# A change to a kernel

A Trainium2 kernel in Tile for eight cores. Each change is traced through the code before it is run; then its result is given, and at the end why.

## The reference

~~~python
import numpy as np
import jax
import jax.numpy as jnp
def _softmax(x, axis=-1):
    return jax.nn.softmax(x, axis=axis)
def _gelu(x):
    return jax.nn.gelu(x, approximate=True)
def _silu(x):
    return jax.nn.silu(x)
def _sigmoid(x):
    return jax.nn.sigmoid(x)
def _layernorm(x, axis=-1, eps=1e-05):
    m = jnp.mean(x, axis=axis, keepdims=True)
    v = jnp.var(x, axis=axis, keepdims=True)
    return (x - m) / jnp.sqrt(v + eps)
def _scatter_add(tgt, idx, src, axis=0):
    return tgt.at[idx].add(src)
def _segment_sum(src, seg, n):
    return jax.ops.segment_sum(src, seg, n)
kernel_name = 'mk_seq_postln_d1_jaxref_r8_450cb3'
def setup_float32(seed: int=0):
    np.random.seed(seed)
    _w = jnp.asarray
    def _L0_attn_setup():
        import jax, jax.numpy as jnp
        import numpy as np
        import math
        EMBED_DIM = 128
        NUM_HEADS = 16
        HEAD_DIM = EMBED_DIM // NUM_HEADS
        key = jax.random.key(0)
        ks = jax.random.split(key, 5)
        B, S, D = (2, 256, EMBED_DIM)
        s = 1.0 / math.sqrt(D)
        x = jax.random.normal(ks[0], (B, S, D), dtype=jnp.float32)
        W_qkv = jax.random.normal(ks[1], (3 * D, D), dtype=jnp.float32) * s
        b_qkv = jax.random.normal(ks[2], (3 * D,), dtype=jnp.float32) * 0.01
        W_out = jax.random.normal(ks[3], (D, D), dtype=jnp.float32) * s
        b_out = jax.random.normal(ks[4], (D,), dtype=jnp.float32) * 0.01
        return {'x': x, 'W_qkv': W_qkv, 'b_qkv': b_qkv, 'W_out': W_out, 'b_out': b_out}
    _L0_attn_in = _L0_attn_setup()
    def _L0_ffn_setup():
        import jax, jax.numpy as jnp
        import numpy as np
        TOP_K = 8
        key = jax.random.key(0)
        ks = jax.random.split(key, 6)
        B, S, D, F, E = (2, 128, 128, 64, 64)
        x = jax.random.normal(ks[0], (B, S, D), dtype=jnp.float32)
        centroids = jax.random.normal(ks[1], (E, D), dtype=jnp.float32) * 0.05
        expert_biases = jnp.zeros((E,), dtype=jnp.float32)
        Ws_up = jax.random.normal(ks[2], (D, F), dtype=jnp.float32) / np.sqrt(D)
        Ws_down = jax.random.normal(ks[3], (F, D), dtype=jnp.float32) / np.sqrt(F)
        W_up = jax.random.normal(ks[4], (E, D, F), dtype=jnp.float32) / np.sqrt(D)
        W_down = jax.random.normal(ks[5], (E, F, D), dtype=jnp.float32) / np.sqrt(F)
        return {'x': x, 'centroids': centroids, 'expert_biases': expert_biases, 'Ws_up': Ws_up, 'Ws_down': Ws_down, 'W_up': W_up, 'W_down': W_down}
    _L0_ffn_in = _L0_ffn_setup()
    _d = {'L0_attn_x': _L0_attn_in['x'], 'L0_attn_W_qkv': _L0_attn_in['W_qkv'], 'L0_attn_b_qkv': _L0_attn_in['b_qkv'], 'L0_attn_W_out': _L0_attn_in['W_out'], 'L0_attn_b_out': _L0_attn_in['b_out'], 'L0_ffn_centroids': _L0_ffn_in['centroids'], 'L0_ffn_expert_biases': _L0_ffn_in['expert_biases'], 'L0_ffn_Ws_up': _L0_ffn_in['Ws_up'], 'L0_ffn_Ws_down': _L0_ffn_in['Ws_down'], 'L0_ffn_W_up': _L0_ffn_in['W_up'], 'L0_ffn_W_down': _L0_ffn_in['W_down']}
    _x0 = _d['L0_attn_x']
    _d['L0_attn_x'] = jax.random.normal(jax.random.fold_in(jax.random.key(0), 1), (4, 1024, 128), dtype=_x0.dtype)
    del _x0
    return _d
def reference_float32(L0_attn_x, L0_attn_W_qkv, L0_attn_b_qkv, L0_attn_W_out, L0_attn_b_out, L0_ffn_centroids, L0_ffn_expert_biases, L0_ffn_Ws_up, L0_ffn_Ws_down, L0_ffn_W_up, L0_ffn_W_down):
    def _L0_attn_ref(x, W_qkv, b_qkv, W_out, b_out):
        import jax, jax.numpy as jnp
        import numpy as np
        import math
        EMBED_DIM = 128
        NUM_HEADS = 16
        HEAD_DIM = EMBED_DIM // NUM_HEADS
        B, S, D = x.shape
        H, Hd = (NUM_HEADS, HEAD_DIM)
        slopes = jnp.power(2.0, 8.0 * jnp.arange(0, -H, -1, dtype=jnp.float32) / H)
        qkv = x @ W_qkv.T + b_qkv
        qkv = qkv.reshape(B, S, 3, H, Hd).transpose(2, 0, 3, 1, 4)
        q, k, v = (qkv[0], qkv[1], qkv[2])
        scores = jnp.einsum('bhqd,bhkd->bhqk', q, k) / math.sqrt(Hd)
        pos = jnp.arange(S)
        rel = jnp.abs(pos[None, :] - pos[:, None]).astype(jnp.float32)
        bias = -slopes[:, None, None] * rel
        probs = jax.nn.softmax(scores + bias[None], axis=-1)
        out = jnp.einsum('bhqk,bhkd->bhqd', probs, v)
        out = out.transpose(0, 2, 1, 3).reshape(B, S, D)
        return out @ W_out.T + b_out
    def _L0_ffn_ref(x, centroids, expert_biases, Ws_up, Ws_down, W_up, W_down):
        import jax, jax.numpy as jnp
        import numpy as np
        TOP_K = 8
        B, S, D = x.shape
        E = centroids.shape[0]
        T = B * S
        xf = x.reshape(T, D)
        shared = jax.nn.silu(xf @ Ws_up) @ Ws_down
        aff = xf @ centroids.T
        biased = aff + expert_biases
        _, idx = jax.lax.top_k(biased, TOP_K)
        sel = jnp.take_along_axis(aff, idx, axis=1)
        w = jax.nn.sigmoid(sel)
        w = w / (jnp.sum(w, axis=-1, keepdims=True) + 1e-08)
        cw = jnp.zeros((T, E), dtype=x.dtype).at[jnp.arange(T)[:, None], idx].add(w)
        h = jax.nn.silu(jnp.einsum('td,edf->etf', xf, W_up))
        y = jnp.einsum('etf,efd->etd', h, W_down)
        routed = jnp.einsum('etd,te->td', y, cw)
        return (shared + routed).reshape(B, S, D)
    x = L0_attn_x
    x = _layernorm(x + _L0_attn_ref(x, L0_attn_W_qkv, L0_attn_b_qkv, L0_attn_W_out, L0_attn_b_out), axis=-1)
    x = _layernorm(x + _L0_ffn_ref(x, L0_ffn_centroids, L0_ffn_expert_biases, L0_ffn_Ws_up, L0_ffn_Ws_down, L0_ffn_W_up, L0_ffn_W_down), axis=-1)
    return x
_drawn_inputs = setup_float32
def setup_float32(seed=0):
    import zlib
    import numpy as np
    out = dict(_drawn_inputs(seed))
    spreads = {'L0_ffn_expert_biases': (0.0, 0.1)}
    factors = {}
    for name, (base, spread) in spreads.items():
        noise = np.random.default_rng([zlib.crc32(name.encode()), seed]).standard_normal(out[name].shape)
        drawn = base * np.exp(spread * noise) if base else spread * noise
        out[name] = jnp.asarray(drawn.astype(out[name].dtype))
    for name, factor in factors.items():
        out[name] = (out[name] * factor).astype(out[name].dtype)
    return out
def setup_inputs():
    return {k: jnp.asarray(v).astype(jnp.bfloat16) for k, v in setup_float32(0).items()}
def reference(**inputs):
    out = reference_float32(**{k: v.astype(jnp.float32) for k, v in inputs.items()})
    return jax.tree.map(lambda v: v.astype(jnp.bfloat16), out)
~~~

## The kernel

This version passes the check below. Parts that the changes do not touch are left out, as marked.

~~~python
from collections import deque
from itertools import chain
import numpy as np
import ml_dtypes
import concourse.bass as bass
import concourse.tile as tile
from concourse import mybir
from concourse.masks import make_identity
BF = mybir.dt.bfloat16
F32 = mybir.dt.float32
ACTF = mybir.ActivationFunctionType
ALU = mybir.AluOpType
AX = mybir.AxisListType
ET = mybir.EngineType
S = 1024
H = 16
E = 64
NQ = 512
GROUPS = [(0, 256), (256, 128), (384, 128)]
NA = 384
MOE_ORDER = {ET.PE, ET.Activation, ET.DVE}
KD = 9
KF = 21
RT8 = float(np.sqrt(8.0))
SHIFT = 16.0
SMAX = 96.0
RDEN_HI = float(np.exp(8.0 + SHIFT))
DEN_HI = float(np.exp(80.0))
DIST = [(SMAX + 8.0 + 24.0) * 2.0 ** (0.5 * h) for h in range(H)]
NB = 6
TORD = (3, 2, 1, 0)
def input_shard_spec():
    return {"L0_attn_x": (("core_a", "core_b"), None, None)}
def _bf(a):
    return np.asarray(a, dtype=np.float32).astype(ml_dtypes.bfloat16)
def _tables():
    slopes = 2.0 ** (-0.5 * np.arange(H))
    ct = np.zeros((128, 3, 4), np.float32)
    tabs = np.zeros((128, S + NQ + 2 * NB), np.float32)
    u = np.arange(S)
    halves = (((u // 128) * 128).astype(np.float32), (u % 128).astype(np.float32))
    k = np.arange(128)
    d = np.abs(k[:, None] - k[None, :])
    mask = np.zeros((128, H, 128), np.float32)
    for h in range(H):
        t, g = divmod(h, 4)
        b = 32 * g
        v = slopes[h] * np.sqrt(8.0)
        mask[:, h, :] = np.exp(-slopes[h] * d)
        if h < NB:
            tabs[b:b + 8, S + NQ + NB * t + h] = 1.0
        ct[b + 8, 0, t] = 1.0
        ct[b + 8, 1:3, t] = float(_bf(-SHIFT * np.sqrt(8.0)))
        for i in range(3):
            p = float(_bf(v))
            v -= p
            for j in range(2):
# ... lines 58 to 63 left out
    for core in range(8):
        if core % 2 == 0:
            pt[core, :, :128] = np.eye(128)
        else:
            pt[core, :, 128:] = np.eye(128)[:, ::-1]
    return ct, _bf(tabs), _bf(mask), _bf(pt)
def _segments(q0, q1, hp):
    segs = []
    dist = max(DIST[hp], DIST[hp + 1])
    for kb in range(8):
# ... lines 74 to 78 left out
        for p, q in zip(cuts, cuts[1:]):
            kind = "m" if q <= 128 * kb else ("p" if p >= 128 * kb + 128 else "d")
            segs.append((kb, p, q, kind))
    return segs
def _units(segs, width=512):
    total = sum(b - a for _, a, b, _ in segs)
    width = -(-total // (-(-total // width)))
    units, cur, used = [], [], 0
    for kb, a, b, kind in segs:
        while a < b:
            n = min(width - used, b - a)
            if n > 0:
# ... lines 91 to 96 left out
    if cur:
        units.append((cur, used))
    return units
def kernel(tc, ins, outs):
    nc = tc.nc
# ... lines 102 to 110 left out
    slope_d = nc.inline_tensor(
        np.concatenate([np.tile(slopes[None, :], (128, 1)), ((rows >= 0) & (rows < KD)).astype(np.float32)], axis=1), name="slope_tab"
# ... lines 113 to 116 left out
    cw_d = [nc.dram_tensor(f"cw_scratch{g}", [2, 32, n], BF) for g, (_, n) in enumerate(GROUPS[:-1])]
    with (
        tc.sbuf_pool(name="const", bufs=1) as cst,
        tc.sbuf_pool(name="work", bufs=2) as wk,
        tc.psum_pool(name="psS", bufs=3) as psS,
        tc.psum_pool(name="psO", bufs=1) as psO,
        tc.psum_pool(name="psM", bufs=1) as psM,
    ):
        def st(shape, dt, name):
            return cst.tile(shape, dt, name=name)
        xs = st([128, 8, 128], BF, "xs")
        pt = st([128, 256], BF, "pt")
        wq = st([128, 3, 128], BF, "wq")
        idb = st([128, 128], BF, "idb")
        ctab = st([128, 3, 4], F32, "ctab")
        tabs = st([128, S + NQ + 2 * NB], BF, "tabs")
# ... lines 133 to 144 left out
        bq = ins["L0_attn_b_qkv"]
        make_identity(nc, idb[:])
        nc.scalar.dma_start(out=wq[:], in_=ins["L0_attn_W_qkv"].rearrange("(a p) d -> p a d", p=128))
        nc.scalar.dma_start(out=xs[:, 0:4, :], in_=x[0, 0:512].rearrange("(b p) d -> p b d", p=128))
# ... lines 149 to 162 left out
        nc.sync.dma_start(out=wsd[:], in_=ins["L0_ffn_Ws_down"][:, :])
        nc.sync.dma_start(out=wu[:], in_=ins["L0_ffn_W_up"].rearrange("e d f -> d e f"))
        nc.sync.dma_start(out=wd[:], in_=ins["L0_ffn_W_down"].rearrange("(i two) f d -> (two f) i d", two=2))
        wpad = st([128, 2, 4, 128], BF, "wpad")
        nc.vector.memset(wpad[:], 0.0)
        nc.vector.memset(idpad[:], 0.0)
        nc.vector.tensor_copy(
            idpad[:].rearrange("p t (g m) -> p (t g) m", m=32)[:, :, 0:8], idb[:].rearrange("p (h m) -> p h m", m=8)
        )
        vaug = st([128, 8, H, 32], BF, "vaug")
        nc.gpsimd.memset(vaug[:, 0:4], 1.0)
        nc.gpsimd.memset(vaug[:, 4:8], 1.0)
        nhalf = st([128, 4], F32, "nhalf")
        nc.gpsimd.memset(nhalf[:], -0.5)
        onev = st([128, 1], BF, "onev")
        nc.gpsimd.memset(onev[:], 1.0)
        attT2 = st([128, 1, 128], BF, "attT2")
        okn = st([NB, 1], BF, "okn")
        dens = st([128, 2, 4, H, 1], F32, "dens")
        lim = st([1, 128], F32, "lim")
        nc.gpsimd.memset(lim[:, 64:128], RDEN_HI)
        onef = st([128, 1], F32, "onef")
        nc.gpsimd.memset(onef[:], 1.0)
        flagi = st([1, 1], mybir.dt.int32, "flagi")
        sqq = st([128, 2, NQ], BF, "sqq")
        sqk = st([128, 2, S], BF, "sqk")
        warm = st([1, 8], F32, "warm")
        nc.vector.memset(warm[:], 0.0)
        idf = st([128, 128], F32, "idf")
        pf = st([128, 128], F32, "pf")
        cvec = st([128, 3, 4], F32, "cvec")
        xT = st([128, S], BF, "xT")
        qT = st([128, 2, 4, NQ], BF, "qT")
        kT = st([128, 4, S], BF, "kT")
        wvo = st([128, 2, 128], BF, "wvo")
        x1 = st([128, 4, 128], F32, "x1")
        x1T = st([128, NQ], F32, "x1T")
        x1b = st([128, NQ], BF, "x1b")
        cwT = st([64, NQ], BF, "cwT")
        res = st([128, 4, 128], BF, "res")
        sel = st([64, E, 64], BF, "sel")
        cenT = st([128, 64], F32, "cenT")
        biasb = st([128, 128], F32, "biasb")
        cwb = [st([128, 32, n], BF, f"cwb{g}") for g, (_, n) in enumerate(GROUPS[:-1])]
        at = [st([128, n // 128, H, 8], BF, f"at{g}") for g, (_, n) in enumerate(GROUPS)]
        osb_all = st([128, 4, NQ], F32, "osb")
        osb = [osb_all[:, :, c0:c0 + n] for c0, n in GROUPS]
        def s_tile(name):
            return psS.tile([128, 2, 512], F32, name=name, tag="S")
        sus = []
        for g, (c0, n) in enumerate(GROUPS):
            for t in TORD:
                ua = _units(_segments(c0, c0 + n, 4 * t))
                ub = _units(_segments(c0, c0 + n, 4 * t + 2))
                m = max(len(ua), len(ub))
                for i in range(m):
                    sus.append((g, t, [u[i] if i < len(u) else None for u in (ua, ub)], i == 0, i == m - 1))
        first = {}
        lastu = {}
        for i, (g, t, us, _, _) in enumerate(sus):
            for hh in range(2):
                if us[hh] is not None:
                    lastu[(g, t, hh)] = i
        def scores(i):
            g, t, us, _, _ = sus[i]
            tiles = []
            work = [[], []]
            for hh in range(2):
                if us[hh] is None:
                    tiles.append(None)
                    continue
                sp = s_tile("sp")
                tiles.append(sp)
                for kb, a, b, kind, off in us[hh][0]:
                    for e in range(2):
                        work[hh].append((sp[:, e, off:off + b - a], 32 * (2 * hh + e), kb, a, b, kind))
            for j in range(0, max(len(w) for w in work), 2):
                for hh in range(2):
                    for o, r0, kb, a, b, kind in work[hh][j:j + 2]:
                        kk = KD if kind == "d" else KF
                        nc.tensor.matmul(
                            o, lhsT=kT[r0:r0 + kk, t, kb * 128:(kb + 1) * 128],
                            rhs=qT[r0:r0 + kk, 1 if kind == "m" else 0, t, a:b],
                            start=True, stop=True,
                        )
            return tiles
        def exps(i, tiles):
            g, t, us, _, _ = sus[i]
            ps = []
            for hh in range(2):
                if us[hh] is None:
                    ps.append(None)
                    continue
                unit, used = us[hh]
                p = wk.tile([128, 2, 512], BF, name="p", tag="p", bufs=8)
                nc.scalar.activation(p[:, :, 0:used], tiles[hh][:, :, 0:used], ACTF.Exp, scale=float(1.0 / RT8))
                ps.append(p)
            return ps
        def masks(i, ps):
            g, t, us, _, _ = sus[i]
            for hh in range(2):
                if us[hh] is None:
                    continue
                hp = 4 * t + 2 * hh
                p = ps[hh]
                for kb, a, b, kind, off in us[hh][0]:
                    if kind == "d":
                        m0 = a - 128 * kb
                        nc.vector.tensor_mul(
                            p[:, :, off:off + b - a], p[:, :, off:off + b - a], mask[:, hp:hp + 2, m0:m0 + b - a]
                        )
        def exact_attention():
            dist = wk.tile([128, 1920], F32, name="dist", tag="dist", bufs=1)
            nc.sync.dma_start(out=dist[:], in_=dist_d[:, :])
            slope = wk.tile([128, H + 4], F32, name="slope", tag="slope", bufs=1)
            nc.sync.dma_start(out=slope[:], in_=slope_d[:, :])
            osx = wk.tile([32, H, 128], F32, name="osx", tag="osx", bufs=1)
            with tc.For_i(0, 4) as jj:
                with tc.For_i(0, 4) as t, tc.For_i(0, 4) as gi:
                    qm = wk.tile([128, 128], BF, name="xqm", tag="xqm", bufs=1)
# ... lines 283 to 286 left out
                    vt = wk.tile([128, 8, 32], BF, name="xvt", tag="xvt", bufs=1)
                    nc.vector.tensor_copy(vt[:], vaug[:, :, bass.ds(t * 4 + gi, 1), :].rearrange("p k o m -> p k (o m)"))
                    sp = s_tile("xs")
                    for a in range(2):
                        nc.tensor.matmul(
                            sp[:, a, :], lhsT=qm[:], rhs=kT[:, bass.ds(t, 1), a * 512:(a + 1) * 512].rearrange("p o k -> p (o k)"),
                            start=True, stop=True,
                        )
                    sb = wk.tile([128, 2, 512], F32, name="xsb", tag="xsb", bufs=1)
# ... lines 296 to 299 left out
                    mx = wk.tile([128, 1], F32, name="xmx", tag="xmx")
                    nc.vector.tensor_reduce(mx[:], sb[:].rearrange("p a n -> p (a n)"), axis=AX.X, op=ALU.max)
                    nc.vector.tensor_scalar(mx[:], mx[:], -1.0 / RT8, None, op0=ALU.mult)
                    p = wk.tile([128, 2, 512], BF, name="p", tag="p", bufs=8)
                    nc.scalar.activation(p[:], sb[:], ACTF.Exp, bias=mx[:], scale=1.0 / RT8)
                    tp = psS.tile([128, 8, 128], BF, name="xtp", tag="S")
                    pk = p[:].rearrange("p a (k n) -> p (a k) n", n=128)
                    for kb in range(8):
                        nc.tensor.transpose(tp[:, kb, :], pk[:, kb, :], idb[:])
                    p2 = wk.tile([128, 8, 128], BF, name="p", tag="p", bufs=8)
                    nc.vector.tensor_copy(p2[:], tp[:])
                    o = psO.tile([32, 128], F32, name="xo", tag="O")
# ... lines 312 to 328 left out
        def norm_out(dn, j0, nt):
            stats = wk.tile([128, nt, 6], F32, name="stats2", tag="stats2")
            mv = wk.tile([128, nt, 2], F32, name="mv2", tag="mv2")
            for j in range(nt):
                nc.vector.bn_stats(stats[:, j, :], dn[:, j, :])
                nc.vector.bn_aggr(mv[:, j, :], stats[:, j, :])
            rstd = rstd_of(mv, nt)
            yield
            for j in range(nt):
                nc.vector.tensor_scalar(
                    res[:, j0 + j, :], dn[:, j, :], mv[:, j, 0:1], rstd[:, j:j + 1], op0=ALU.subtract, op1=ALU.mult
                )
# ... lines 341 to 344 left out
        def shared(g0, c0, n, shs=None):
            sh = s_tile("sh")[0:64, 0, 0:n]
            nc.tensor.matmul(sh, lhsT=wsu[:], rhs=x1b[:, c0:c0 + n], start=True, stop=True)
            if shs is None:
                shs = wk.tile([64, n], BF, name=f"shs{g0}", tag=f"shs{g0}", bufs=1)
            nc.scalar.activation(shs[:], sh, ACTF.Silu)
            return shs
        def up(k, hs=None):
            g, u = mu[k]
# ... lines 354 to 356 left out
            for i in range(npu):
                pr = u * npu + i
                nc.tensor.matmul(
                    uv[:, i, :], lhsT=wu[:, 2 * pr:2 * pr + 2, :].rearrange("p e f -> p (e f)"),
                    rhs=x1b[:, c0:c0 + n], start=True, stop=True,
                )
            if hs is None:
                hs = wk.tile([128, npu, n], BF, name="hs", tag="hs", bufs=5)
            nc.scalar.activation(hs[:], uv, ACTF.Silu)
            return hs
        def spread_pe(k):
            g, u = mu[k]
            if g < len(cwb):
                return None
            c0, n = GROUPS[g]
            npu = 1024 // n
            bv = s_tile("bc")[:].rearrange("p a b -> p (a b)").rearrange("p (i n) -> p i n", n=n)
            for i in range(npu):
                pr = u * npu + i
                nc.tensor.matmul(
                    bv[:, i, :], lhsT=sel[:, 2 * pr:2 * pr + 2, :].rearrange("p e f -> p (e f)"),
                    rhs=cwT[:, c0:c0 + n], start=True, stop=True,
                )
            return bv
        def gate(k, hs, gs=None, bv=None):
            g, u = mu[k]
            c0, n = GROUPS[g]
            npu = 1024 // n
            if gs is None:
                gs = wk.tile([128, npu, n], BF, name="gs", tag="gs", bufs=4)
            if g < len(cwb):
                nc.vector.tensor_mul(gs[:], hs[:], cwb[g][:, u * npu:(u + 1) * npu, :])
            else:
                nc.vector.tensor_mul(gs[:], hs[:], bv)
            return gs
        def down(k, gs):
            g, u = mu[k]
            c0, n = GROUPS[g]
            npu = 1024 // n
            for i in range(npu):
                pr = u * npu + i
                if c0 < NA:
                    nc.tensor.matmul(
                        dn_a[0][:, c0:c0 + n], lhsT=wd[:, pr, :], rhs=gs[:, i, :], start=False, stop=(pr == 31),
                        skip_group_check=True,
                    )
                else:
                    nc.tensor.matmul(
                        dn_b[0][:, 0, :], lhsT=gs[:, i, :], rhs=wd[:, pr, :], start=False, stop=(pr == 31),
                        skip_group_check=True,
                    )
        oacc = {}
        def pvs(i, ps):
            g, t, us, fst, lst = sus[i]
            c0, n = GROUPS[g]
            if fst:
                oacc[0] = psO.tile([128, n], F32, name="o", tag="O")
            o = oacc[0]
            work = [[], []]
            for hh in range(2):
                if us[hh] is None:
                    continue
                merged = []
                for kb, a, b, kind, off in us[hh][0]:
                    if merged and merged[-1][0] == kb and merged[-1][2] == a:
                        merged[-1][2] = b
                    else:
                        merged.append([kb, a, b, off])
                for mi, (kb, a, b, off) in enumerate(merged):
                    last = lastu[(g, t, hh)] == i and mi == len(merged) - 1
                    for e in range(2):
                        work[hh].append((kb, a, b, off, 2 * hh + e, e, last))
            for j in range(0, max(len(w) for w in work), 2):
                for hh in range(2):
                    for kb, a, b, off, gi, e, last in work[hh][j:j + 2]:
                        key = (g, t, gi)
                        nc.tensor.matmul(
                            o[32 * gi:32 * gi + 32, a - c0:b - c0],
                            lhsT=vaug[:, kb, 4 * t + gi, :], rhs=ps[hh][:, e, off:off + b - a],
                            start=key not in first, stop=last, skip_group_check=True,
                            tile_position=(0, 32 * gi),
                        )
                        first[key] = True
            if lst:
                nc.vector.tensor_copy(osb[g][:, t, :], o[:])
        with tc.manual_schedule(engines={ET.PE, ET.Activation, ET.DVE}):
            nc.scalar.activation(warm[:], warm[:], ACTF.Exp)
            wT = psM.tile([128, 3, 128], BF, name="wT", tag="M")
            for a in range(3):
                nc.tensor.transpose(wT[:, a, :], wq[:, a, :], idb[:])
            for a in range(2):
                nc.vector.tensor_copy(
                    wpad[:, a].rearrange("p t (g m) -> p (t g) m", m=32)[:, :, 0:8],
                    wT[:, a, :].rearrange("p (h m) -> p h m", m=8),
                )
            nc.scalar.copy(wvo[:, 0, :], wT[:, 2, :])
            xps = []
            for half in range(2):
                xp = s_tile("xp")[:, 0, :]
                xps.append(xp)
                for j in range(4):
                    b = half * 4 + j
                    o = xp[:, j * 128:(j + 1) * 128]
                    nc.tensor.matmul(o, lhsT=xs[:, b, :], rhs=pt[:, 0:128], start=True, stop=False)
                    nc.tensor.matmul(o, lhsT=xs[:, 7 - b, :], rhs=pt[:, 128:256], start=False, stop=True)
                if half == 0:
                    nc.vector.tensor_copy(xT[:, 0:256], xps[0][:, 0:256])
                    nc.vector.tensor_copy(xT[:, 256:512], xps[0][:, 256:512])
                    bp = psO.tile([128, 4, 2], F32, name="bp", tag="O")
                    for t in range(4):
                        nc.tensor.matmul(bp[:, t, :], lhsT=idpad[:, t, :], rhs=bcol[:], start=True, stop=True)
                    for w, a in ((0, 1), (1, 0), (2, 0)):
                        nc.vector.tensor_add(cvec[:, w, :], ctab[:, w, :], bp[:, :, a])
                    k0 = s_tile("k0")
                    for c in (0, 256):
                        nc.tensor.matmul(k0[:, 0, c:c + 256], lhsT=wpad[:, 1, TORD[0], :], rhs=xT[:, c:c + 256], start=True, stop=True)
                        nc.tensor.matmul(k0[:, 1, c:c + 256], lhsT=wpad[:, 0, TORD[0], :], rhs=xT[:, c:c + 256], start=True, stop=True)
            nc.scalar.copy(xT[:, 512:1024], xps[1])
            def evac_k(t, ps, c0, a, b):
                nc.vector.scalar_tensor_tensor(
                    kT[:, t, c0 + a:c0 + b], ps[:, a:b], cvec[:, 0, t:t + 1], tabs[:, c0 + a:c0 + b], op0=ALU.add, op1=ALU.add
                )
            def proj_k(t, c0, ps):
                nc.tensor.matmul(ps, lhsT=wpad[:, 1, t, :], rhs=xT[:, c0:c0 + 512], start=True, stop=True)
                evac_k(t, ps, c0, 0, 512)
            def evac_q(t, ps, w, a, b):
                nc.vector.scalar_tensor_tensor(
                    qT[:, w, t, a:b], ps[:, a:b], cvec[:, 1 + w, t:t + 1], tabs[:, S + a:S + b],
                    op0=ALU.add, op1=ALU.add if w == 0 else ALU.subtract,
                )
            def proj_v(half, ps):
                for j in range(4):
                    kb = half * 4 + j
                    nc.tensor.matmul(
                        ps[:, j * 128:(j + 1) * 128], lhsT=xT[:, kb * 128:(kb + 1) * 128], rhs=wvo[:, 0, :], start=True, stop=True
                    )
                nc.vector.tensor_copy(
                    vaug[:, half * 4:half * 4 + 4, :, 0:8], ps.rearrange("p (b h m) -> p b h m", b=4, m=8)
                )
# ... lines 496 to 501 left out
            m1 = psM.tile([128, 512], F32, name="m1", tag="M")
# ... lines 503 to 505 left out
            def fill_setup():
                ps = psM.tile([128, 512], F32, name="f", tag="M")
                proj_k(TORD[0], 512, ps[:])
                nc.vector.tensor_copy(idf[:], idb[:])
                yield 1.0
                ps = psM.tile([128, 512], F32, name="f", tag="M")
                proj_v(1, ps[:])
                yield 1.0
                for t in TORD[1:]:
                    ps = psM.tile([128, 512], F32, name="f", tag="M")
                    proj_k(t, 0, ps[:])
                    yield 1.0
                    ps = psM.tile([128, 512], F32, name="f", tag="M")
                    nc.tensor.matmul(ps[:], lhsT=wpad[:, 0, t, :], rhs=xT[:, 0:512], start=True, stop=True)
                    for w in range(2):
                        evac_q(t, ps[:], w, 0, 512)
                    yield 1.5
                    ps = psM.tile([128, 512], F32, name="f", tag="M")
# ... lines 524 to 528 left out
                nc.vector.tensor_add(pf[:], pt[:, 0:128], pt[:, 128:256])
                nc.gpsimd.tensor_copy(sel[:], idb[0:64, 0:64].unsqueeze(2).broadcast_to([64, E, 64]))
                ps = psM.tile([128, 128], BF, name="f", tag="M")
                nc.tensor.transpose(ps[:], wo[:], idb[:])
                nc.vector.tensor_copy(wvo[:, 1, :], ps[:])
                bvr = wk.tile([128, 128], BF, name="bvr", tag="bvr")
                nc.vector.tensor_copy(bvr[:], bvc[:].broadcast_to([128, 128]))
                yield 1.2
                ps = psM.tile([128, 128], F32, name="f", tag="M")
                nc.tensor.matmul(ps[:], lhsT=bvr[:], rhs=wvo[:, 1, :], start=True, stop=True)
                nc.vector.tensor_add(biasb[:], ps[:], boutb[:])
                yield 0.8
                ps = psM.tile([128, 64], BF, name="f", tag="M")
                nc.tensor.transpose(ps[:], cen[:], idb[0:64, 0:64])
                nc.vector.tensor_copy(cenT[:], ps[:])
                yield 0.8
            def guard():
                onesb = tabs[:, S + NQ:].rearrange("p (t h) -> p t h", t=2)
                top = wk.tile([NB, 4], F32, name="gtop", tag="gtop")
                for i, sq in enumerate((sqq, sqk[:, :, 0:512], sqk[:, :, 512:1024])):
                    ps = psM.tile([NB, 512], F32, name="f", tag="M")
# ... lines 550 to 557 left out
                ps = psM.tile([1, 1], F32, name="f", tag="M")
                nc.tensor.matmul(ps[:], lhsT=okn[:], rhs=onev[0:NB], start=True, stop=True)
                nc.vector.tensor_scalar(lim[:, 0:64], ps[:].broadcast_to([1, 64]), float(NB), DEN_HI, op0=ALU.is_equal, op1=ALU.mult)
                yield 1.1
            def check():
                ps = s_tile("f")[0:1, 0, 0:128]
                nc.tensor.matmul(ps, lhsT=onef[:], rhs=dens[:].rearrange("p w j h o -> p (w j h o)"), start=True, stop=True)
                yield
                junk = wk.tile([1, 128], F32, name="junk", tag="junk", bufs=1)
                nc.vector.scalar_tensor_tensor(
                    junk[:], ps, 1.0, lim[:], op0=ALU.mult, op1=ALU.is_le, accum_out=flagi[:]
                )
            def norm_t(g, ta, tb, check_it=False):
                nt = GROUPS[g][1] // 128
                m = tb - ta
                ot = psM.tile([128, nt, m, 128], F32, name="ot", tag="M")
                for t in range(ta, tb):
                    for j in range(nt):
                        nc.tensor.transpose(ot[:, j, t - ta, :], osb[g][:, t, j * 128:(j + 1) * 128], idf[:])
                ov = ot[:].rearrange("p j t (g m) -> p j (t g) m", m=32)
                j0 = GROUPS[g][0] // 128
                rden = dens[:, 1, j0:j0 + nt, 4 * ta:4 * tb, :]
                nc.vector.reciprocal(rden, ov[:, :, :, 8:9])
                nc.vector.tensor_copy(dens[:, 0, j0:j0 + nt, 4 * ta:4 * tb, :], ov[:, :, :, 8:9])
                chk = check() if check_it else iter(())
                next(chk, None)
                nc.vector.tensor_mul(
                    at[g][:, :, 4 * ta:4 * tb, :], ov[:, :, :, 0:8], rden.broadcast_to([128, nt, 4 * m, 8])
                )
                next(chk, None)
            def norm_step(g, t):
                norm_t(g, t, 4)
                yield 1.7
            def pre_post(g):
                nt = GROUPS[g][1] // 128
                norm_t(g, 0, {0: 2, 1: 4, 2: 1}[g], g == 2)
                yield (1.7 if nt == 2 else 1.1)
                aT = psM.tile([128, nt, 128], BF, name="aT", tag="M")
                for j in range(nt):
                    nc.tensor.transpose(aT[:, j, :], at[g][:, j].rearrange("p h m -> p (h m)"), idb[:])
                attT = attT2 if g == 2 else wk.tile([128, nt, 128], BF, name="attT", tag="attT")
                nc.vector.tensor_copy(attT[:], aT[:])
                return attT
            def fill_post(g):
                c0, n = GROUPS[g]
                nt = n // 128
                j0 = c0 // 128
                if g == 2:
                    attT = attT2
                else:
                    attT = yield from pre_post(g)
                    yield 0.8
                z = psM.tile([128, nt, 128], F32, name="z", tag="M")
                for j in range(nt):
                    jj = j0 + j
                    nc.tensor.matmul(z[:, j, :], lhsT=pt[:, 0:128], rhs=xs[:, jj, :], start=True, stop=False)
                    nc.tensor.matmul(z[:, j, :], lhsT=pt[:, 128:256], rhs=xs[:, 7 - jj, :], start=False, stop=False)
                    nc.tensor.matmul(z[:, j, :], lhsT=attT[:, j, :], rhs=wvo[:, 1, :], start=False, stop=True)
                zsb = wk.tile([128, nt, 128], F32, name="zsb", tag="zsb")
                nc.vector.tensor_add(zsb[:], z[:], biasb[:].unsqueeze(1).broadcast_to([128, nt, 128]))
                stats = wk.tile([128, nt, 6], F32, name="stats", tag="stats")
                mv = wk.tile([128, nt, 2], F32, name="mv", tag="mv")
                for j in range(nt):
                    nc.vector.bn_stats(stats[:, j, :], zsb[:, j, :])
                    nc.vector.bn_aggr(mv[:, j, :], stats[:, j, :])
                rstd = rstd_of(mv, nt)
                for j in range(nt):
                    nc.vector.tensor_scalar(
                        x1[:, j0 + j, :], zsb[:, j, :], mv[:, j, 0:1], rstd[:, j:j + 1], op0=ALU.subtract, op1=ALU.mult
                    )
                yield (3.4 if nt == 2 else 2.2)
                xt = psM.tile([128, nt, 128], F32, name="xt", tag="M")
                for j in range(nt):
                    nc.tensor.transpose(xt[:, j, :], x1[:, j0 + j, :], pf[:])
                nc.vector.tensor_copy(x1T[:, c0:c0 + n], xt[:].rearrange("p j q -> p (j q)"))
                nc.vector.tensor_copy(x1b[:, c0:c0 + n], x1T[:, c0:c0 + n])
                yield 1.0
                af = psM.tile([128, nt, E], F32, name="af", tag="M")
                for j in range(nt):
                    nc.tensor.matmul(
                        af[:, j, :], lhsT=x1T[:, c0 + j * 128:c0 + (j + 1) * 128], rhs=cenT[:], start=True, stop=True
                    )
                sg = wk.tile([128, nt, E], F32, name="sg", tag="sg")
                nc.scalar.activation(sg[:], af[:], ACTF.Tanh, scale=0.5)
                bi = wk.tile([128, nt, E], F32, name="bi", tag="bi")
                nc.vector.tensor_add(bi[:], af[:], ebias[:].unsqueeze(1).broadcast_to([128, nt, E]))
                top = wk.tile([128, nt, 8], F32, name="top", tag="top")
                rep = wk.tile([128, nt, E], F32, name="rep", tag="rep")
                for j in range(nt):
                    nc.vector.max(top[:, j, :], bi[:, j, :])
                    nc.vector.match_replace(
                        out=rep[:, j, :], in_to_replace=top[:, j, :], in_values=bi[:, j, :], imm_value=-3.0e38
                    )
                msk = wk.tile([128, nt, E], F32, name="msk", tag="msk")
                nc.vector.tensor_tensor(msk[:], rep[:], bi[:], op=ALU.not_equal)
                yield 1.2
                w2 = wk.tile([128, nt, E], F32, name="w2", tag="w2")
                nc.vector.tensor_scalar(sg[:], sg[:], 0.5, 0.5, op0=ALU.mult, op1=ALU.add)
                nc.vector.tensor_mul(w2[:], sg[:], msk[:])
                sm = wk.tile([128, nt, 1], F32, name="sm", tag="sm")
# ... lines 658 to 660 left out
                cw = wk.tile([128, nt, E], BF, name="cw", tag="cw")
                nc.vector.tensor_mul(cw[:], w2[:], sm[:].broadcast_to([128, nt, E]))
                yield (2.6 if nt == 2 else 2.0)
                cT = psM.tile([64, nt, 128], BF, name="cT", tag="M")
                for j in range(nt):
                    nc.tensor.transpose(cT[:, j, :], cw[:, j, :], idb[:])
                nc.vector.tensor_copy(cwT[:, c0:c0 + n], cT[:].rearrange("p j q -> p (j q)"))
                if g == 0:
                    spread(g)
                yield 0.6
            def spread(g):
                    c0, n = GROUPS[g]
                    nc.sync.dma_start(out=cw_d[g][:, :, :].rearrange("two i n -> i two n"), in_=cwT[:, c0:c0 + n])
                    for e2 in range(2):
                        nc.sync.dma_start(
                            out=cwb[g][64 * e2:64 * e2 + 64].rearrange("p i n -> p (i n)"),
                            in_=cw_d[g][e2].rearrange("i n -> (i n)").unsqueeze(0).partition_broadcast(64),
                        )
            def rstd_of(mv, nt):
                vpe = wk.tile([128, nt], F32, name="vpe", tag="vpe")
                nc.vector.tensor_scalar(vpe[:], mv[:, :, 1], 1e-5, None, op0=ALU.add)
                rstd = wk.tile([128, nt], F32, name="rstd", tag="rstd")
                nc.gpsimd.tensor_tensor(rstd[:], vpe[:], nhalf[:, 0:nt], op=ALU.pow)
                return rstd
            fills = deque([fill_setup()])
            background = guard()
            def fill_step():
                while fills:
                    d = next(fills[0], None)
                    if d is not None:
                        return d
                    fills.popleft()
                return 0.0
            def add_fill(gen):
                fills.append(gen)
            pend = deque()
            def retire():
                i, ps = pend.popleft()
                pvs(i, ps)
                g, t, _, _, lst = sus[i]
                if lst and (g, t) == (0, 2):
                    return norm_step(g, t)
                if lst and t == TORD[-1] and g < 2:
                    return fill_post(g)
                return iter(())
            clock = 0.0
            ready = [0.0, 20.0]
            def slot(now):
                if fills and ready[0] <= now:
                    ready[0] = now + fill_step()
                elif ready[1] <= now:
                    ready[1] = now + (next(background, None) or 0.0)
            for i in range(len(sus)):
                span = sum(0.17 + u[1] / 700.0 for u in sus[i][2] if u is not None)
                ps = exps(i, tiles)
                if len(pend) == 2:
                    add_fill(retire())
                slot(clock)
                if i + 1 < len(sus):
                    tiles = scores(i + 1)
                slot(clock + 0.5 * span)
                masks(i, ps)
                pend.append((i, ps))
                clock += span
            for _ in background:
                pass
            while fills:
                fill_step()
            retire()
            norm_t(2, 1, 4)
            retire()
            ahead = [up(0), up(1)]
            for _ in pre_post(2):
                pass
            shs = shared("a", 0, NA)
            gated = [gate(k, ahead[k]) for k in range(2)]
        safe = nc.values_load(flagi[:], min_val=0, max_val=128)
        with tc.If(safe < 128, preferred_fallthrough_block=False):
            exact_attention()
            for k in range(2):
                up(k, ahead[k])
                gate(k, ahead[k], gated[k])
            shared("a", 0, NA, shs)
        with tc.manual_schedule(engines=MOE_ORDER):
            spread(1)
            def fill_out(g):
                c0, n = GROUPS[g]
                ds = wk.tile([128, n], F32, name="dsa", tag="dsa", bufs=2)
                nc.vector.tensor_add(ds[:], dn_a[0][:, c0:c0 + n], x1T[:, c0:c0 + n])
                yield
                dt = s_tile("dta")[:, 0, 0:n].rearrange("p (j d) -> p j d", d=128)
                for j in range(n // 128):
                    nc.tensor.transpose(dt[:, j, :], ds[:, j * 128:(j + 1) * 128], idf[:])
                yield from norm_out(dt, c0 // 128, n // 128)
                send(g)
                yield
            def open_b(shs):
                dn = psM.tile([128, 1, 128], F32, name="dnb", tag="M")
                nc.tensor.matmul(dn[:, 0, :], lhsT=pf[:], rhs=x1[:, NA // 128, :], start=True, stop=False, skip_group_check=True)
                nc.tensor.matmul(dn[:, 0, :], lhsT=shs[:], rhs=wsd[:], start=False, stop=False, skip_group_check=True)
                dn_b[0] = dn
            def post_b():
                c0, n = GROUPS[2]
                j = c0 // 128
                z = psM.tile([128, 1, 128], F32, name="z", tag="M")
                nc.tensor.matmul(z[:, 0, :], lhsT=pt[:, 0:128], rhs=xs[:, j, :], start=True, stop=False)
                nc.tensor.matmul(z[:, 0, :], lhsT=pt[:, 128:256], rhs=xs[:, 7 - j, :], start=False, stop=False)
                nc.tensor.matmul(z[:, 0, :], lhsT=attT2[:, 0, :], rhs=wvo[:, 1, :], start=False, stop=True)
                zsb = wk.tile([128, 128], F32, name="zsb", tag="zsb")
                nc.vector.tensor_add(zsb[:], z[:, 0, :], biasb[:])
                stats = wk.tile([128, 6], F32, name="stats", tag="stats")
                mv = wk.tile([128, 1, 2], F32, name="mv", tag="mv")
# ... lines 773 to 780 left out
                xt = psM.tile([128, 128], F32, name="xt", tag="M")
# ... lines 782 to 786 left out
                af = psM.tile([128, E], F32, name="af", tag="M")
                nc.tensor.matmul(af[:], lhsT=x1T[:, c0:c0 + n], rhs=cenT[:], start=True, stop=True)
                yield
                bi = wk.tile([128, E], F32, name="bi", tag="bi")
                nc.vector.tensor_add(bi[:], af[:], ebias[:])
                sg = wk.tile([128, E], F32, name="sg", tag="sg")
                nc.scalar.activation(sg[:], af[:], ACTF.Tanh, scale=0.5)
                top = wk.tile([128, 8], F32, name="top", tag="top")
                rep = wk.tile([128, E], F32, name="rep", tag="rep")
                nc.vector.max(top[:], bi[:])
                nc.vector.match_replace(out=rep[:], in_to_replace=top[:], in_values=bi[:], imm_value=-3.0e38)
                msk = wk.tile([128, E], F32, name="msk", tag="msk")
# ... lines 799 to 801 left out
                w2 = wk.tile([128, E], F32, name="w2", tag="w2")
                sm = wk.tile([128, 1], F32, name="sm", tag="sm")
# ... lines 804 to 808 left out
                cw = wk.tile([128, E], BF, name="cw", tag="cw")
                nc.vector.tensor_scalar(cw[:], w2[:], sm[:, 0:1], None, op0=ALU.mult)
                yield
                cT = psM.tile([64, 128], BF, name="cT", tag="M")
                nc.tensor.transpose(cT[:], cw[:], idb[:])
                yield
                nc.vector.tensor_copy(cwT[:, c0:c0 + n], cT[:])
                yield
            def moe():
# ... lines 818 to 823 left out
                def fill_out_b():
                    yield from norm_out(dn_b[0], NA // 128, 1)
                    send(lastg)
                    yield
                def u():
                    k = nu - left_up[0]
                    if k < nu:
                        hs.append(up(k))
                        left_up[0] -= 1
                def g(bv=None):
                    k = len(gs)
                    gs[k] = gate(k, hs.popleft(), bv=bv)
                def d(k):
                    down(k, gs[k])
                    gr = mu[k][0]
                    left[gr] -= 1
                    if left[gr] == 0:
                        outs_.append(fill_out_b() if gr == lastg else fill_out(gr))
                def p():
                    next(post, None)
                def o():
                    for it in list(outs_):
                        if next(it, 0) == 0:
                            outs_.remove(it)
                left_up = [nu - 2]
# ... lines 849 to 851 left out
                dn_a[0] = psO.tile([128, NA], F32, name="dna", tag="O")
                nc.tensor.matmul(dn_a[0][:], lhsT=wsd[:], rhs=shs[:], start=True, stop=False, skip_group_check=True)
                d(0)
                p()
# ... lines 856 to 883 left out
                d(nu - 1)
                while outs_:
                    o()
            every = [st([128, 8, n], BF, f"every{g}") for g, (_, n) in enumerate(GROUPS)]
            o4 = out.rearrange("(b) (hf j p) d -> p b hf j d", hf=2, p=128)
            def send(k):
                ev, (c0, n) = every[k], GROUPS[k]
                cc.remote_dma_broadcast_einops(
                    ev[:], res[:].rearrange("p j d -> p (j d)")[:, c0:c0 + n],
                    remote_sem=cc.sems[k], repeat="R p f -> S p R f",
                )
            def store(cc, k):
                ev, (c0, n) = every[k], GROUPS[k]
                cc.wait_inc(cc.sems[k], 16, acquire=[ev[:]])
                for j in range(n // 128):
                    jj = c0 // 128 + j
                    for hf in range(2):
                        dj = jj if hf == 0 else 3 - jj
                        src = ev[:, :, j * 128:(j + 1) * 128].rearrange("p (b hf) d -> p b hf d", hf=2)
                        (nc.sync if hf == 0 else nc.scalar).dma_start(out=o4[:, :, hf, dj, :], in_=src[:, :, hf, :])
            with tc.collective(replica_groups=[list(range(8))], shared_outs=[e[:] for e in every], sems=3) as cc:
                moe()
# ... lines 906 to 909 left out
~~~

## The check

Each version is built for the chip and then run in the instruction-level simulator with its race detector on. The run must end, and the outputs must be finite and agree with the reference within bounds. A version can fail by a data race, a semaphore race, a deadlock, NaN or inf, wrong values, a read of memory that it has not written, or a refusal by the build. The simulator fills memory that was never written with NaN and refuses most reads of bytes that still belong to an earlier tile. Tile gives a tile its slot at its first write; tiles of one tag take their slots in the order in which the code first writes them, while other ready work may be reordered; a deadlock over slots is found when the kernel is built.

## Change 1, to the kernel above

~~~diff
--- before.py
+++ after.py
@@ -20,7 +20,7 @@
 NA = 384
 MOE_ORDER = {ET.PE, ET.Activation, ET.DVE}
 KD = 9
-KF = 21
+KF = 32
 RT8 = float(np.sqrt(8.0))
 SHIFT = 16.0
 SMAX = 96.0
@@ -28,6 +28,7 @@
 DEN_HI = float(np.exp(80.0))
 DIST = [(SMAX + 8.0 + 24.0) * 2.0 ** (0.5 * h) for h in range(H)]
 NB = 6
+BUSY = 768
 TORD = (3, 2, 1, 0)
 def input_shard_spec():
     return {"L0_attn_x": (("core_a", "core_b"), None, None)}
@@ -410,7 +411,7 @@
             g, t, us, fst, lst = sus[i]
             c0, n = GROUPS[g]
             if fst:
-                oacc[0] = psO.tile([128, n], F32, name="o", tag="O")
+                oacc[0] = psO.tile([128, 512], F32, name="o", tag="O")
             o = oacc[0]
             work = [[], []]
             for hh in range(2):
@@ -438,7 +439,7 @@
                         )
                         first[key] = True
             if lst:
-                nc.vector.tensor_copy(osb[g][:, t, :], o[:])
+                nc.vector.tensor_copy(osb[g][:, t, :], o[:, 0:n])
         with tc.manual_schedule(engines={ET.PE, ET.Activation, ET.DVE}):
             nc.scalar.activation(warm[:], warm[:], ACTF.Exp)
             wT = psM.tile([128, 3, 128], BF, name="wT", tag="M")
@@ -705,6 +706,10 @@
                 return iter(())
             clock = 0.0
             ready = [0.0, 20.0]
+            def keep_busy(cols):
+                while cols > 0 and 0 in oacc:
+                    nc.tensor.matmul(oacc[0][:, 256:512], lhsT=idb[:], rhs=xT[:, 0:256], start=True, stop=True, skip_group_check=True)
+                    cols -= 256
             def slot(now):
                 if fills and ready[0] <= now:
                     ready[0] = now + fill_step()
@@ -719,6 +724,7 @@
                 if i + 1 < len(sus):
                     tiles = scores(i + 1)
                 slot(clock + 0.5 * span)
+                keep_busy(BUSY)
                 masks(i, ps)
                 pend.append((i, ps))
                 clock += span
~~~

### Trace

1. The hunks, in order.
 - `KF` goes from 21 to 32: the contraction rows of "m" and "p" score matmuls on `kT` and `qT`.
 - `BUSY = 768` is a new constant.
 - The `o` tile (tag "O", psO) widens from `[128, n]` to `[128, 512]` F32.
 - The evacuation reads `o[:, 0:n]`.
 - `keep_busy` is new: a matmul of `idb` and `xT[:, 0:256]` into `oacc[0][:, 256:512]`, `start=True`.
 - The loop calls `keep_busy(BUSY)` between the second `slot` and `masks`.

2. KF. Are rows 21 to 31 of each 32-row block written? `evac_k` and `evac_q` write all 128 partitions of `kT` and `qT`. The added rows are `wpad` columns left at `memset(wpad[:], 0.0)`, plus `cvec` and `tabs`. Part of `_tables` is left out, but `KF = 21` counts 8 + 1 + 12 rows (`range(3)`, `range(2)`, two position halves), so the added rows should be zero products. Start rows 0/32/64/96 with 32 rows stay inside 128. No fault is shown.

3. The wider tile. 512 F32 are 2048 bytes, one bank. psS takes 3 x 2 banks, psO 1, psM 1: eight, unchanged. The copy reads only columns that pvs writes, and its output shape matches `osb`.

4. Operands and order of `keep_busy`. `idb` and `xT[:, 0:256]` are written before the loop. 128 x 128 by 128 x 256, bf16, is legal into one bank. `cols` runs 768, 512, 256: three matmuls. At i=0 and i=1 `0 in oacc` is false; at i=2 `pvs(0)` has run. After an evacuation the old tile is still named: its dummy follows the `tensor_copy`, and Tile orders that pair within the tensor. The next `o` is first written later on PE. The pvs matmuls also span all 128 rows, so they are not different row tiles. No cycle or race appears.

5. Does `start=True` on columns 256:512 touch columns 0:n? The Trainium skill's PSUM page says that such a matmul clears the written bits, not the data, over the whole 2 KiB bank on every quadrant written. Here that is all four quadrants. The pvs group is still open: its later matmuls have `start=key not in first`, hence False, and would overwrite where the bit is clear. `skip_group_check=True` silences the group check, not this effect.

6. Does a group span several trips? For g=0, t=3, the distance is at least 8192, so all keys should stay: 8 x 256 = 2048 columns, four units of 512. `pvs(0)` starts; dummies at i=2 clear; `pvs(1)` overwrites the first sum, adds within its unit; dummies at i=3 clear again. Only the last unit's keys survive. Partial sums are lost on every schedule.

7. Is the result just finite but wrong? `norm_t` takes numerator and denominator from this same `o`. For g=0, t=1, head 4, slope is 0.25 and the pair's distance is about 724. Part of `_segments` is left out; cutting at that distance gives kb0 to kb5 256 columns each, kb6 about 212, kb7 about 84: near 1832, so four units of about 458. The last unit starts near column 94 of kb5, then takes kb6 from about column 44. Columns 44 to 93 are therefore first written in it by kb6, with keys about 674 or more away. The exponent there is near -16 - 168, below F32 range, so `p` is zero, and numerator and denominator are overwritten with zero.

8. `nc.vector.reciprocal(rden, ov[:, :, :, 8:9])` then takes 1/0, giving inf, and `nc.vector.tensor_mul(at[g]...)` forms 0 times inf, NaN. This goes into `attT`, `z` and `x1` of group 0.

9. Could the guard rescue it? `check` compares sums with `lim` by `is_le`; inf fails, so `safe < 128` and `exact_attention()` runs. Its rest is left out, so whether the final output is repaired cannot be settled. That rescue comes after the inf and NaN have already been computed. Even t=3 exceeds the limit: query 0 sees keys at least 768 away at slope 1/64, a reciprocal near e^24 for one row alone.

10. Weighing. Certain on every schedule is the cleared accumulation in step 5. Its first forbidden value is the inf of step 8, followed by NaN, before the fallback. Finite wrong values are second; a pass through the exact path is the remaining doubt. The forecast is non-finite values on the way.

Verdict before the run: it produces NaN or inf (chance of passing: 13 in 100).

### Result

The version produced NaN or inf.

~~~text
concourse.bass_interp.WorkerFailure: Worker process crashed during simulation: 1 (exit code 1), 2 (exit code 1), 3 (exit code 1), 4 (exit code 1), 5 (exit code 1), 6 (exit code 1), 7 (exit code 1), 8 (exit code 1)
Worker 1 raised bass_rust.NonfiniteError: dens_163 has 9040 nonfinite elements, 55.17578125%
(The other workers' errors are in this exception's `raised`, and on stderr.)
~~~

## Trying a fix

Steps 5 to 8 found it. `dens_163` is the tile `dens`; its 9040 elements are 55.17578125% of 16384. The message does not say how many are unwritten. The line at fault is the `keep_busy` matmul's `start=True`. The repair must leave the open sums' written bits alone, within the same bank.

~~~diff
--- before.py
+++ after.py
@@ -709,5 +709,5 @@
             def keep_busy(cols):
                 while cols > 0 and 0 in oacc:
-                    nc.tensor.matmul(oacc[0][:, 256:512], lhsT=idb[:], rhs=xT[:, 0:256], start=True, stop=True, skip_group_check=True)
+                    nc.tensor.matmul(oacc[0][:, 256:512], lhsT=idb[:], rhs=xT[:, 0:256], start=False, stop=True, skip_group_check=True)
                     cols -= 256
             def slot(now):
~~~

With `start=False` the dummy clears no bits. Each new `o` is opened by `pvs` with both pairs present, so all four quadrants are cleared before its first dummy, which overwrites columns 256:512; later ones add finite values there, and nothing reads them. The bank count stays eight. The remaining risks are an objection to that unstarted column range, a hidden ordering fault against the evacuation, and the left-out table rows behind `KF = 32`. These weigh little. Chance of passing: 85 in 100.

The patched version was refused by the build.

~~~text
(TensorScalarPtr: I-1579)Source Kernel "test_kernel:timed_kernel"File "kernel.py",line 568 [INTERNAL_ERROR] [NCC_IXCG995] DveReadAccumulator output must be a floating-point type, but it is Dtype::int32 - Please open a support ticket at https:/issues/new. You may also be able to obtain more information using the 'XLA_IR_DEBUG' and 'XLA_HLO_DEBUG' environment variables.
~~~

### A second try, on top of the first

The non-finite report is gone, and a build refusal has come up. NCC_IXCG995 says that `DveReadAccumulator` output must be floating point but is `Dtype::int32`. The only printed `accum_out=` is in `check`: its `scalar_tensor_tensor` writes the sum of the `is_le` results to `flagi[:]`, which is created as `mybir.dt.int32`. Change 1 leaves both lines alone, although the unchanged kernel is stated to pass; why the refusal appears now is not shown by the message. The build needs a float accumulator output, while `nc.values_load(flagi[:], min_val=0, max_val=128)` needs an integer. So the sum goes to a new F32 tile and a Vector copy converts it. Retyping `flagi` itself would hand float bits to the load.

~~~diff
--- before.py
+++ after.py
@@ -186,4 +186,5 @@
         nc.gpsimd.memset(onef[:], 1.0)
         flagi = st([1, 1], mybir.dt.int32, "flagi")
+        flagf = st([1, 1], F32, "flagf")
         sqq = st([128, 2, NQ], BF, "sqq")
         sqk = st([128, 2, S], BF, "sqk")
@@ -567,6 +568,7 @@
                 junk = wk.tile([1, 128], F32, name="junk", tag="junk", bufs=1)
                 nc.vector.scalar_tensor_tensor(
-                    junk[:], ps, 1.0, lim[:], op0=ALU.mult, op1=ALU.is_le, accum_out=flagi[:]
-                )
+                    junk[:], ps, 1.0, lim[:], op0=ALU.mult, op1=ALU.is_le, accum_out=flagf[:]
+                )
+                nc.vector.tensor_copy(flagi[:], flagf[:])
             def norm_t(g, ta, tb, check_it=False):
                 nt = GROUPS[g][1] // 128
~~~

The accumulator now writes F32, as the message asks. The sum of 128 zeros and ones is a whole number up to 128, exact in F32, so the converting copy gives `flagi` the same count and `safe < 128` keeps its meaning. Tile orders the copy after the sum and before the load. The new tile holds four bytes per row. Remaining risks are another refusal in left-out lines or a late fault of the dummies; both look small. Chance of passing: 85 in 100.

The patched version passed the check.

The run confirms that with `start=False` and the float accumulator the version builds and its outputs agree; the patched version was not run on a chip. The patch cures both faults and gives up no part of the change: three dummies, `KF = 32` and the wide tile stay, at the price of one small tile and one copy. The `flagf` hunk was not run without the first. Why the refusal had not come up before stays open.

## Why change 1 failed

The deciding rule is from the Trainium skill's PSUM page: a `start=True` matmul clears the written bits of the whole bank in every quadrant it writes. Before the change, only each key's first `pvs` matmul did so, in its own quadrant, before that quadrant's sums began.

The second fault has its rule on the Trainium skill's page on scalar operands and state of the Vector engine: the instruction that reads the accumulator fails a type check at compile time on int32. An F32 output followed by a converting copy meets it.

A chip is harmed by the first fault too: the PSUM page reports such lost sums as measured on trn2, without an error. Whether `exact_attention()` would then restore the output is not printed and not run.

The trace in hindsight. The forecast was right, by the right cause. Step 5 decided it, and steps 7 and 8 carried it to the reciprocal. Recounted: three dummies of 256 columns; 2048 columns in four units; both hold. Step 7 leaned on left-out parts of `_segments`, as it said, and step 2 on `_tables`; the patched version keeps `KF = 32` and passes, which bears step 2 out. The first run stopped on non-finite `dens`, so step 9's doubt about the fallback did not matter to the check. The trace did not foresee the refusal of the int32 accumulator output, on lines that the change leaves alone.

To carry over. When a filler matmul is added to a PSUM bank that holds an open accumulation, check its `start` flag against the whole bank and its quadrants, not against the columns it writes; then follow the lost sums to any reciprocal.
